# Moving the transfers that place the row-maximum shifts into the query stack from the sync queue to the scalar queue, with the planner's cost for that step adjusted

A Trainium2 kernel in raw Bass, reviewed for correctness before it was run.

## The reference

~~~python
import numpy as np
import jax
import jax.numpy as jnp
def _softmax(x, axis=-1):
    return jax.nn.softmax(x, axis=axis)
def _gelu(x):
    return jax.nn.gelu(x, approximate=True)
def _silu(x):
    return jax.nn.silu(x)
def _sigmoid(x):
    return jax.nn.sigmoid(x)
def _layernorm(x, axis=-1, eps=1e-05):
    m = jnp.mean(x, axis=axis, keepdims=True)
    v = jnp.var(x, axis=axis, keepdims=True)
    return (x - m) / jnp.sqrt(v + eps)
def _scatter_add(tgt, idx, src, axis=0):
    return tgt.at[idx].add(src)
def _segment_sum(src, seg, n):
    return jax.ops.segment_sum(src, seg, n)
kernel_name = 'mk_adaln_d1_jaxref_r8_b3495e'
def setup_inputs(seed: int=0):
    np.random.seed(seed)
    _w = jnp.asarray
    def _L0_attn_setup():
        import jax, jax.numpy as jnp
        import numpy as np
        NUM_GROUPS = 8
        key = jax.random.key(seed)
        k1, k2, k3, k4 = jax.random.split(key, 4)
        B, S, D = (1, 512, 128)
        hidden_states = jax.random.normal(k1, (B, S, D), dtype=jnp.float32)
        Wq = jax.random.normal(k2, (D, D), dtype=jnp.float32) * D ** (-0.5)
        Wk = jax.random.normal(k3, (D, D), dtype=jnp.float32) * D ** (-0.5)
        Wv = jax.random.normal(k4, (D, D), dtype=jnp.float32) * D ** (-0.5)
        return {'hidden_states': hidden_states, 'Wq': Wq, 'Wk': Wk, 'Wv': Wv}
    _L0_attn_in = _L0_attn_setup()
    def _L0_ffn_setup():
        import jax, jax.numpy as jnp
        import numpy as np
        TOP_P = 0.3
        key = jax.random.key(seed)
        k1, k2, k3, k4 = jax.random.split(key, 4)
        B, S, D, H, E = (4, 512, 128, 128, 8)
        x = jax.random.normal(k1, (B, S, D), dtype=jnp.float32)
        gate_W = jax.random.normal(k2, (E, D), dtype=jnp.float32) / np.float32(np.sqrt(D))
        expert_W = jax.random.normal(k3, (E, H, D), dtype=jnp.float32) / np.float32(np.sqrt(D))
        out_W = jax.random.normal(k4, (D, H), dtype=jnp.float32) / np.float32(np.sqrt(H))
        return {'x': x, 'gate_W': gate_W, 'expert_W': expert_W, 'out_W': out_W}
    _L0_ffn_in = _L0_ffn_setup()
    _L0_c = _w((lambda *s: np.random.randn(*s).astype(np.float32) * 0.05)(1, 128))
    _L0_wmod = _w((lambda *s: np.random.randn(*s).astype(np.float32) * 0.05)(128, 6 * 128) * 128 ** (-0.5))
    _d = {'L0_attn_hidden_states': _L0_attn_in['hidden_states'], 'L0_attn_Wq': _L0_attn_in['Wq'], 'L0_attn_Wk': _L0_attn_in['Wk'], 'L0_attn_Wv': _L0_attn_in['Wv'], 'L0_ffn_gate_W': _L0_ffn_in['gate_W'], 'L0_ffn_expert_W': _L0_ffn_in['expert_W'], 'L0_ffn_out_W': _L0_ffn_in['out_W'], 'L0_c': _L0_c, 'L0_wmod': _L0_wmod}
    _x0 = _d['L0_attn_hidden_states']
    _d['L0_attn_hidden_states'] = jax.random.normal(jax.random.fold_in(jax.random.key(seed), 1), (1, 2048, 128), dtype=_x0.dtype)
    del _x0
    return _d
def reference(L0_attn_hidden_states, L0_attn_Wq, L0_attn_Wk, L0_attn_Wv, L0_ffn_gate_W, L0_ffn_expert_W, L0_ffn_out_W, L0_c, L0_wmod):
    def _L0_attn_ref(hidden_states, Wq, Wk, Wv):
        import jax, jax.numpy as jnp
        import numpy as np
        NUM_GROUPS = 8
        B, S, D = hidden_states.shape
        H = NUM_GROUPS
        hd = D // H
        scale = hd ** 0.5
        q = (hidden_states @ Wq.T).reshape(B, S, H, hd).transpose(0, 2, 1, 3)
        k = (hidden_states @ Wk.T).reshape(B, S, H, hd).transpose(0, 2, 1, 3)
        v = (hidden_states @ Wv.T).reshape(B, S, H, hd).transpose(0, 2, 1, 3)
        scores = jnp.einsum('bhqd,bhkd->bhqk', q, k) / scale
        causal = jnp.tril(jnp.ones((S, S), dtype=bool))
        scores = jnp.where(causal[None, None], scores, jnp.float32(-jnp.inf))
        probs = jax.nn.softmax(scores, axis=-1)
        context = jnp.einsum('bhqk,bhkd->bhqd', probs, v)
        context = context.transpose(0, 2, 1, 3).reshape(B, S, D)
        return context
    def _L0_ffn_ref(x, gate_W, expert_W, out_W):
        import jax, jax.numpy as jnp
        import numpy as np
        TOP_P = 0.3
        B, S, D = x.shape
        E = gate_W.shape[0]
        N = B * S
        p = jax.nn.softmax(jnp.einsum('bsd,ed->bse', x, gate_W), axis=-1).reshape(N, E)
        tpi = (p > TOP_P).astype(jnp.int32)
        cnt = jnp.sum(tpi[:, :, None] == jnp.arange(E)[None, None, :], axis=1)
        scale = cnt.astype(x.dtype) * p
        x2 = x.reshape(N, D)
        h = jnp.einsum('nd,ehd->neh', x2, expert_W)
        final = jnp.einsum('neh,ne->nh', h, scale)
        out = jnp.einsum('nh,dh->nd', final, out_W).reshape(B, S, D)
        return out
    x = L0_attn_hidden_states
    mod = (_silu(L0_c) @ L0_wmod).reshape(L0_c.shape[0], 6, 1, -1)
    sa, ca, ga, sb, cb, gb = (mod[:, 0], mod[:, 1], mod[:, 2], mod[:, 3], mod[:, 4], mod[:, 5])
    ga = (2 * (ga >= 0) - 1) * jnp.maximum(jnp.abs(ga), 0.25)
    gb = (2 * (gb >= 0) - 1) * jnp.maximum(jnp.abs(gb), 0.25)
    h = _layernorm(x, axis=-1) * (1 + ca) + sa
    x = x + ga * _L0_attn_ref(h, L0_attn_Wq, L0_attn_Wk, L0_attn_Wv)
    h = _layernorm(x, axis=-1) * (1 + cb) + sb
    x = x + gb * _L0_ffn_ref(h, L0_ffn_gate_W, L0_ffn_expert_W, L0_ffn_out_W)
    return x
_drawn_inputs = setup_inputs
def setup_inputs(seed=0):
    import zlib
    import numpy as np
    out = dict(_drawn_inputs(seed))
    spreads = {}
    factors = {}
    for name, (base, spread) in spreads.items():
        noise = np.random.default_rng([zlib.crc32(name.encode()), seed]).standard_normal(out[name].shape)
        drawn = base * np.exp(spread * noise) if base else spread * noise
        out[name] = jnp.asarray(drawn.astype(out[name].dtype))
    for name, factor in factors.items():
        out[name] = (out[name] * factor).astype(out[name].dtype)
    return out
~~~

## The kernel before

This version passed the check below.

Parts that the change does not touch are left out, as marked.

~~~python
from contextlib import ExitStack
import concourse.bass as bass
from concourse import mybir
F32 = mybir.dt.float32
BF16 = mybir.dt.bfloat16
ALU = mybir.AluOpType
ACT = mybir.ActivationFunctionType
AX = mybir.AxisListType
P = 128
S, D = 2048, 128
NH = 8
HD = D // NH
NE = 8
TOP_P = 0.3
EPS = 1e-5
GATE_FLOOR = 0.25
NT = S // P
TG = 4
GROUP = TG * P
NG = S // GROUP
HALF = 4
BLOCKS = [(0, 4), (4, 4), (8, 4), (12, 2), (14, 2)]
NB = len(BLOCKS)
GATE_STEPS = 6
NI = 2 * NB
VW = 32
PRODUCTS = [(0, 0), (0, 1), (0, 2), (1, 0), (1, 1), (1, 2), (2, 0)]
NPR = len(PRODUCTS)
ROWS = NPR * HD
SHIFT_ROWS = 2
SCORE_SCALE = HD ** -0.5
MASKED = -(2.0 ** 100)
BANKS = 7
PROB_BUFS = 4
PREPARED_AFTER = {2: 1, 3: 2}
WARM = (11, 1, 2, 8)
FILL_TO_TAKE = 250
TAKE_TO_FILL = 360
ROWS_TO_SCORES = 1500
STACKS_TO_MAXIMA = 1800
PROBS_V_PASSES = 500
KEEP_PAIR = 50
FIRST_ROWS_EARLY = 300
BIAS = (0, 0, 0, 0, 400, 0)
BACKLOG = {"act": 0.45, "vec": 0.15, "pool": 0, "sp": 0}
BANK = 512
ACT_STAGES = {"spread", "weights", "ffn_weights", "norm_t", "values", "max_t", "scores", "norm2_t"}
VEC_STAGES = {"modulation", "expert_out", "project", "maxima", "context_t", "logits", "ffn"}
PAIR_STAGES = {"modulation", "maxima", "ffn"}
def item_batches():
    return [(n, j) for n in range(NI) for j in range(sum(BLOCKS[n // 2]))]
def score_width(n, j):
    first, tiles = BLOCKS[n // 2]
    return (tiles - max(0, j - first)) * P
def maxima_width(n, i, c):
    return min(BANK, (BLOCKS[n // 2][0] + i + 1) * P - c * BANK)
# ... lines 57 to 60 left out
def maxima_units(n):
    return [("maxima", n, i, e, c) for i in range(BLOCKS[n // 2][1]) for e in range(HALF // 2)
            for c in range(key_chunks(n))]
def token_stats(name, k):
# ... lines 65 to 68 left out
    return (token_stats("stats", g) + [("normalize", g), ("norm_t", g), ("project", g, 1), ("project", g, 0),
                                       ("middle", g, 1), ("middle", g, 0)] + stack_loads(g) + [("values", g)])
def finish(k):
    return (token_stats("stats2", k) + [("normalize2", k), ("norm2_t", k), ("logits", k), ("gate_shift", k)]
            + [("gate", k, m) for m in range(GATE_STEPS)] + [("ffn", k)])
def estimate(s, batches):
    kind = s[0]
    if kind == "scores":
        n, j = batches[s[1]]
        w = score_width(n, j) * HALF // score_slots(n)
        mask = [("pool", 600)] if j >= BLOCKS[n // 2][0] and s[2] == score_slots(n) - 1 else []
        return w / 2.4 + 3, [("act", w / 1.2 + 51)] + mask, 200
    if kind == "maxima":
        w = maxima_width(s[1], s[2], s[4])
        return w / 1.2 + 6 + (110 if s[4] == key_chunks(s[1]) - 1 else 0), [("vec", 2 * w * 1.042 + 65)], 200
    if kind == "probs_v":
        return score_width(*batches[s[1]]) * 4 / 2.4 + 80, [], PROBS_V_PASSES
    if kind == "middle":
        return 0, [("act", 520), ("pool", 1113) if s[1] else ("vec", 600)], 200
    if kind == "warm":
        return 213 * s[1], [], 0
    pe, takers, passes = {
        "silu": (0, [("vec", 1100)], 200), "spread_zeros": (0, [("pool", 2300)], 0),
        "spread_rows": (0, [("pool", 4400)], 0),
        "constants": (0, [("pool", 6800)], 0),
        "weights": (330, [("act", 370)], 200), "ffn_weights": (110, [("act", 220)], 200),
        "modulation": (440, [("vec", 470)], 200), "expert_out": (430, [("vec", 340)], 200),
        "gates": (0, [("vec", 1300)], 200), "spread": (640, [("act", 480)], 200),
        "tile_stats": (0, [("vec", 800)], 100), "mean_var": (0, [("vec", 300)], 100),
        "stats": (0, [("vec", 150), ("pool", 1000)], 200), "stats2": (0, [("vec", 150), ("pool", 1000)], 200),
        "normalize": (0, [("act", 1600)], 200), "normalize2": (0, [("act", 1600)], 200),
        "norm_t": (430, [("act", 620)], 200), "norm2_t": (430, [("act", 620)], 200),
        "project": (855, [("act", 480), ("vec", 600)], 200),
        "values": (860, [("act", 480)], 200),
        "max_reduce": (0, [("vec", 100)], 100), "max_high": (0, [("vec", 80)], 100),
        "max_sum": (0, [("vec", 90)], 100), "context_add": (0, [("vec", 350)], 100),
        "max_t": (220, [("act", 480), ("sp", 1200)], ROWS_TO_SCORES),
        "store": (0, [("sp", 1700)], 2400), "stack": (0, [("sp", 950)], 0), "context": (0, [("act", 480)], 200),
        "context_t": (430, [("vec", 650)], 200), "logits": (30, [("vec", 450)], 300),
        "gate_shift": (0, [("act", 200)], 200), "gate": (0, [("vec", 95)], 100),
        "ffn": (1720, [("vec", 2100)], 200)}[kind]
    if kind in ("context", "context_t", "context_add"):
        share = BLOCKS[s[1] // 2][1] / TG
    elif kind in ("tile_stats", "mean_var") and s[1] == "stats2":
        share = BLOCKS[s[2]][1] / TG
    elif kind in ("normalize2", "norm2_t", "ffn"):
        share = BLOCKS[s[1]][1] / TG
    else:
        share = 1
    return pe * share, [(engine, ns * share) for engine, ns in takers], passes
def plan():
    batches = item_batches()
    maxima = [maxima_units(n) for n in range(NI)]
    last_batch = {n: b for b, (n, _) in enumerate(batches)}
    fixed = [("warm", WARM[0]), ("spread_zeros",)] + token_stats("stats", 0)
    fixed += [("silu",), ("normalize", 0), ("weights",), ("modulation",), ("ffn_weights",), ("spread_rows",)]
    fixed += token_stats("stats", 1)
    fixed += [("gates",), ("warm", WARM[1]),
             ("norm_t", 0), ("warm", WARM[2]), ("project", 0, 1), ("project", 0, 0), ("constants",),
             ("middle", 0, 1), ("middle", 0, 0), ("normalize", 1), ("expert_out",), ("warm", WARM[3])]
    spreads = [("spread", h, qk) for h in range(NH) for qk in (1, 0)]
    by_pair = [[m for m in maxima[n] if m[3] == e] for n in range(2) for e in range(2)]
    fixed += spreads[0:4] + [("norm_t", 1)] + spreads[4:6]
    fixed += [("project", 1, 1), ("project", 1, 0), ("middle", 1, 1), ("middle", 1, 0)]
    for m, spread in zip(by_pair[0], spreads[6:8] + spreads[8:10]):
        fixed += [m, spread]
    fixed += stack_loads(1)[:1]
    for m, spread in zip(by_pair[1], spreads[10:12] + [("values", 0), ("values", 1)]):
        fixed += [m, spread]
    maxima_stream = by_pair[2] + spreads[12:16] + by_pair[3] + [m for n in range(2, NI) for m in maxima[n]]
    streams = [[], [(name, n) for n in range(NI) for name in ("max_reduce", "max_high", "max_sum", "max_t")],
               stack_loads(1)[1:] + prepare(2) + prepare(3), maxima_stream,
               [("probs_v", b) for b in range(len(batches))],
               [("scores", b, e) for b, (n, _) in enumerate(batches) for e in range(score_slots(n))]]
    before = {("tile_stats", "stats", g): ("max_sum", n) for g, n in PREPARED_AFTER.items()}
    for n in range(NI):
        before[("max_reduce", n)] = maxima[n][-1]
        before[("max_high", n)] = ("max_reduce", n)
        before[("max_sum", n)] = ("max_high", n)
        before[("max_t", n)] = ("max_sum", n)
        before[("context", n)] = ("probs_v", last_batch[n])
        before[("context_t", n)] = ("context", n)
# ... lines 151 to 156 left out
    order, banks, last_users = [], {}, {}
    done, now = {}, {"pe": 0.0, "act": 0.0, "vec": 0.0, "pool": 0.0, "sp": 0.0}
    empty = [0.0] * BANKS
    user = [None] * BANKS
    def ready(s):
        if s[0] == "scores":
            needs = [("max_t", batches[s[1]][0])] + ([("probs_v", s[1] - PROB_BUFS)] if s[1] >= PROB_BUFS else [])
        elif s[0] == "probs_v":
            n, j = batches[s[1]]
# ... lines 166 to 175 left out
        if s[0] == "stack":
            return max(done[needs[0]], now["sp"] - 500)
        late = STACKS_TO_MAXIMA if s[0] == "maxima" and chunk else 0
        return max([done[m] for m in needs] + [0.0]) + late
    def choose_banks(s):
        if s[0] in PAIR_STAGES:
            first = min(range(0, BANKS - 1, 2), key=lambda b: max(empty[b:b + 2]))
            return [first, first + 1]
        if s[0] in ACT_STAGES or s[0] in VEC_STAGES:
            def cost_of(b):
# ... lines 186 to 189 left out
    def place(s, start, used):
# ... lines 191 to 194 left out
        for engine, ns in takers:
            hears = FILL_TO_TAKE if on_pe or engine in ("pool", "sp") else 0
            now[engine] = end = max(now[engine], end + hears) + ns
            if engine not in ("pool", "sp"):
                taken_out = end
        banks[s] = used
# ... lines 201 to 227 left out
def block_kernel(nc, x_in, wq_in, wk_in, wv_in, gate_w_in, expert_w_in, out_w_in, c_in, wmod_in, out):
    steps, banks_of, last_users = plan()
    batches = item_batches()
    last_batch = {n: b for b, (n, _) in enumerate(batches)}
    act_slot = {s: k for k, s in enumerate([s for s in steps if s[0] in ACT_STAGES])}
    vec_slot = {s: k for k, s in enumerate([s for s in steps if s[0] in VEC_STAGES])}
    diagonal = [b for b, (n, j) in enumerate(batches) if j >= BLOCKS[n // 2][0]]
# ... lines 235 to 239 left out
    with ExitStack() as ctx:
        def sb(name, shape, dt):
            return ctx.enter_context(nc.sbuf_tensor(name, shape, dt))
        def sem(name):
            return ctx.enter_context(nc.semaphore(name))
        ps = ctx.enter_context(nc.psum_tensor("ps", [P, BANKS, BANK], F32))
        ctx_ps = ctx.enter_context(nc.psum_tensor("ctx_ps", [P, BANK], F32))
# ... lines 247 to 280 left out
        left = sb("left", [P, 2, GROUP], F32)
        q_stack = sb("q_stack", [P, NH, S], BF16)
        k_stack = sb("k_stack", [P, NH, S], BF16)
        v_aug = sb("v_aug", [P, NT, NH, VW], F32)
        part_max = sb("part_max", [P, 2, TG, HALF, NG], F32)
        neg_max = sb("neg_max", [P, TG * HALF], F32)
        max_piece = sb("max_piece", [P, 2, TG, SHIFT_ROWS, HALF], BF16)
        max_row = sb("max_row", [SHIFT_ROWS * HALF, 2, GROUP], BF16)
        spread = sb("spread", [P, 2, 3, NH, NPR, HD], BF16)
        probs = sb("probs", [P, PROB_BUFS, HALF, GROUP], F32)
        ctx_t = sb("ctx_t", [P, 2, GROUP], F32)
        ctx_norm = sb("ctx_norm", [P, TG, HALF * HD], F32)
        sum_inv = sb("sum_inv", [P, TG, HALF], F32)
        h2_t = sb("h2_t", [P, GROUP], F32)
        top = sb("top", [P, TG], F32)
# ... lines 296 to 304 left out
        scratch = nc.dram_tensor("piece_scratch", (3, 2, D, S), BF16, kind="Internal").ap()
# ... lines 306 to 312 left out
        act_filled = sem("act_filled")
        act_drained = sem("act_drained")
        vec_filled = sem("vec_filled")
        vec_drained = sem("vec_drained")
# ... lines 317 to 330 left out
        max_ready = sem("max_ready")
        max_in = [sem(f"max_in{n}") for n in range(NI)]
        masked = sem("masked")
        pv_done = sem("pv_done")
# ... lines 335 to 337 left out
        CONSTS = dict(ident=2, ones=3, half_neg=4, spread=5 + 2 * NPR, ident_bf=7 + 2 * NPR,
# ... lines 339 to 344 left out
            before = sum(norm_tiles[m][1] for m in range(k) if by_vec_norm[m] == by_vec_norm[k])
            engine.wait_ge(vec_normed if by_vec_norm[k] else act_normed, before + tiles)
        x_tiles = x_in.rearrange("b (t p) d -> p (b t) d", p=P)
        out_tiles = out.rearrange("b (t p) d -> p (b t) d", p=P)
        block = ctx.enter_context(nc.Block())
        @block.sync
        def _(sp):
            for g in range(NG):
                sp.dma_start(x_sb[:, TG * g:TG * g + TG, :],
                             x_tiles[:, TG * g:TG * g + TG, :]).then_inc(x_in_sem[g], 16)
                if g == 0:
                    for k, w in ((2, wv_in), (3, out_w_in)):
                        sp.dma_start(w_sb[:, k, :], w).then_inc(w_in, 16)
                    sp.dma_start(gate_w[:, :], gate_w_in).then_inc(w_in, 16)
            sp.dma_start(expert_w[:, :, :], expert_w_in[0:2].rearrange("e h d -> h e d")).then_inc(expert_in, 16)
            sp.wait_ge(const_ready, CONSTS["ones_row"])
            sp.dma_start(k_stack[ROWS:ROWS + SHIFT_ROWS, :, :],
                         ones_row[:, :].unsqueeze(1).broadcast_to([SHIFT_ROWS, NH, S])).then_inc(ones_in, 16)
            for step in steps:
                if step[0] == "store":
                    g = step[1]
                    cols = slice(g * GROUP, (g + 1) * GROUP)
                    for k in range(3):
                        sp.wait_ge(piece_ready[k], 2 * g + 2)
                        sp.dma_start(scratch[k, :, :, cols].rearrange("a p c -> p a c"),
                                     piece[k][:, :, cols]).then_inc(stored[g] if k < 2 else stored_lo[g], 16)
                elif step[0] == "stack":
                    _, g, r = step
                    cols = slice(g * GROUP, (g + 1) * GROUP)
                    sp.wait_ge(stored[g], 32)
                    if 2 in PRODUCTS[r]:
                        sp.wait_ge(stored_lo[g], 16)
                    for qk, stack in enumerate((q_stack, k_stack)):
                        sp.dma_start(stack[r * HD:(r + 1) * HD, :, cols],
                                     scratch[PRODUCTS[r][qk], qk, :, cols].rearrange("(h p) c -> p h c", p=HD)
                                     ).then_inc(stack_in[g], 16)
                elif step[0] == "max_t":
                    n = step[1]
                    (tile, tiles), first = BLOCKS[n // 2], HALF * (n % 2)
                    sp.wait_ge(act_drained, act_slot[step] + 1)
                    for a in range(SHIFT_ROWS):
                        sp.dma_start(q_stack[ROWS + a:ROWS + a + 1, first:first + HALF, tile * P:(tile + tiles) * P],
                                     max_row[HALF * a:HALF * (a + 1), n % 2, 0:tiles * P]).then_inc(max_in[n], 16)
                elif step[0] == "ffn":
                    first, tiles = BLOCKS[step[1]]
                    sp.wait_ge(vec_drained, vec_slot[step] + 1)
                    sp.dma_start(out_tiles[:, first:first + tiles, :],
                                 result[:, step[1] % 2, 0:tiles]).then_inc(out_stored[step[1]], 16)
            for k in range(NB):
                sp.wait_ge(out_stored[k], 16)
        @block.gpsimd
        def _(pool):
            pool.memset(ident[:, :], 0.0).then_inc(const_ready, 1)
            pool.wait_ge(const_ready, 1)
            pool.affine_select(out=ident[:, :], in_=ident[:, :], compare_op=ALU.not_equal, fill=1.0, base=0,
                               pattern=[[-1, P]], channel_multiplier=1).then_inc(const_ready, 1)
            pool.memset(ones[:, :], 1.0).then_inc(const_ready, 1)
            pool.memset(half_neg[:, :], -0.5).then_inc(const_ready, 1)
            for step in steps:
                if step[0] in ("stats", "stats2"):
                    k = norm_no[step]
                    if k == 0:
                        pool.wait_ge(const_ready, CONSTS["half_neg"])
                    pool.wait_ge(var_ready, k + 1)
                    if k >= 2:
                        wait_normed(pool, k - 2, norm_tiles[k - 2][1])
                    tiles = norm_tiles[k][1]
                    pool.tensor_tensor(rstd[:, k % 2, 0:tiles], var_eps[:, k % 2, 0:tiles], half_neg[:, 0:tiles],
                                       ALU.pow).then_inc(rstd_ready if by_vec_norm[k] else pool_order, 1)
                    if by_vec_norm[k]:
                        continue
                    pool.wait_ge(pool_order, k + 1 - sum(by_vec_norm[:k]))
                    pool.tensor_tensor(norm_shift[:, k % 2, 0:tiles], neg_mean[:, k % 2, 0:tiles],
                                       rstd[:, k % 2, 0:tiles], ALU.mult).then_inc(rstd_ready, 1)
                elif step[0] == "spread_zeros":
                    pool.memset(spread[:, :, :, :, :, :].rearrange("p a k h r d -> p (a k h r d)").bitcast(F32),
                                0.0).then_inc(const_ready, 1)
                elif step[0] == "spread_rows":
                    pool.wait_ge(const_ready, CONSTS["half_neg"] + 1)
# ... lines 424 to 448 left out
                elif step[0] == "scores" and step[1] in diagonal and step[2] == score_slots(batches[step[1]][0]) - 1:
                    b = step[1]
                    q0 = first_query(b)
                    part = probs[:, b % PROB_BUFS, :, q0:q0 + P]
                    pool.wait_ge(act_drained, act_slot[step] + 1)
                    pool.affine_select(out=part, in_=part, compare_op=ALU.is_ge, fill=0.0, base=0,
                                       pattern=[[0, HALF], [1, P]], channel_multiplier=-1).then_inc(masked, 1)
        @block.scalar
        def _(act):
            def drained(instruction):
                instruction.then_inc(act_drained, 1)
            act.dma_start(c_col[:, :], c_in.rearrange("a d -> d a")).then_inc(c_loaded, 16)
            act.dma_start(wmod[:, :, :], wmod_in.rearrange("d (s n) -> d s n", s=6)).then_inc(mod_in, 16)
# ... lines 462 to 465 left out
            for step in steps:
                if step in act_slot:
                    k = act_slot[step]
                    bank = ps[:, banks_of[step][0], :]
                    act.wait_ge(act_filled, k + 1)
                if step[0] == "scores":
                    _, b, e = step
                    n = batches[b][0]
                    q0, tiles = first_query(b), BLOCKS[n // 2][1]
                    heads = HALF // score_slots(n)
                    if b >= PROB_BUFS:
                        act.wait_ge(pv_done, b - PROB_BUFS + 1)
# ... lines 478 to 480 left out
                elif step[0] == "spread":
                    _, h, qk = step
                    drained(act.copy((q_stack, k_stack)[qk][0:ROWS, h, 0:GROUP], bank[0:ROWS, :]))
                elif step[0] == "weights":
                    drained(act.copy(w_t[:, :, :], bank[:, 0:3 * D].rearrange("p (w n) -> p w n", w=3)))
                elif step[0] == "ffn_weights":
                    act.copy(out_w_t[:, :], bank[:, 0:D])
                    drained(act.copy(gate_w_t[:, :], bank[:, D:D + NE]))
                elif step[0] in ("normalize", "normalize2") and not by_vec_norm[norm_no[("stats" + step[0][9:], step[1])]]:
                    k = norm_no[("stats" + step[0][9:], step[1])]
                    if k >= 2:
                        name, h = norms[k - 2]
                        act.wait_ge(act_filled, act_slot[("norm" + name[5:] + "_t", h)] + 1)
                    act.wait_ge(rstd_ready, k + 1)
                    first, tiles = norm_tiles[k]
                    for t in range(tiles):
                        act.activation(normed[:, k % 2, t, :], x_sb[:, first + t, :], ACT.Identity,
                                       scale=rstd[:, k % 2, t:t + 1],
                                       bias=norm_shift[:, k % 2, t:t + 1]).then_inc(act_normed, 1)
                elif step[0] == "middle":
                    _, g, qk = step
                    act.wait_ge(vec_drained, vec_slot[("project", g, qk)] + 1)
                    act.copy(piece[1][:, qk, g * GROUP:(g + 1) * GROUP], left[:, qk, :]).then_inc(piece_ready[1], 1)
                elif step[0] == "norm_t":
                    g = step[1]
                    act.wait_ge(vec_drained, vec_slot[("modulation",)] + 1)
                    drained(act.activation(h_t[:, g * GROUP:(g + 1) * GROUP], bank, ACT.Identity,
                                           scale=mod_col[:, 2:3], bias=mod_col[:, 0:1]))
                elif step[0] == "project":
                    _, g, qk = step
                    act.wait_ge(vec_filled, vec_slot[step] + 1)
                    act.copy(piece[0][:, qk, g * GROUP:(g + 1) * GROUP],
                             ps[:, banks_of[step][0], :]).then_inc(piece_ready[0], 1)
                elif step[0] == "values":
                    g = step[1]
                    act.wait_ge(const_ready, CONSTS["v_one"])
                    drained(act.copy(v_aug[:, TG * g:TG * g + TG, :, 0:HD],
                                     bank.rearrange("p (t h d) -> p t h d", t=TG, h=NH)))
                elif step[0] == "max_t":
                    n = step[1]
                    if n >= 2:
                        act.wait_ge(max_in[n - 2], 16 * SHIFT_ROWS)
                    tiles = BLOCKS[n // 2][1]
                    rows = bank.bitcast(BF16)[0:SHIFT_ROWS * HALF, 0:tiles * P]
                    drained(act.copy(max_row[:, n % 2, 0:tiles * P], rows))
                elif step[0] == "context":
                    n = step[1]
                    act.wait_ge(pv_done, last_batch[n] + 1)
                    if n >= 2:
                        act.wait_ge(vec_filled, vec_slot[("context_t", n - 2)] + 1)
                    queries = BLOCKS[n // 2][1] * P
                    act.copy(ctx_t[:, n % 2, 0:queries], ctx_ps[:, 0:queries]).then_inc(ctx_copied, 1)
                elif step[0] == "norm2_t":
                    g = step[1]
                    if g:
                        act.wait_ge(vec_filled, vec_slot[("ffn", g - 1)] + 1)
                    queries = BLOCKS[g][1] * P
                    drained(act.activation(h2_t[:, 0:queries], bank[:, 0:queries], ACT.Identity,
                                           scale=mod_col[:, 3:4], bias=mod_col[:, 1:2]))
                elif step[0] == "gate_shift":
                    g = step[1]
                    act.wait_ge(vec_drained, vec_slot[("logits", g)] + 1)
                    tiles = BLOCKS[g][1]
                    act.activation(gate_e[:, 0:tiles, :], shifted[:, 0:tiles, :], ACT.Exp).then_inc(gate_exp, 1)
        @block.vector
        def _(dve):
            chain = [0]
            made = {}
            def make(step, instruction):
                chain[0] += 1
                instruction.then_inc(vec_order, 1)
                made[step] = chain[0]
            def link(instruction):
                chain[0] += 1
                instruction.then_inc(vec_order, 1)
                dve.wait_ge(vec_order, chain[0])
            dve.memset(zeros[:, :], 0.0).then_inc(zeros_ready, 1)
            for step in steps:
                if step in vec_slot:
                    k = vec_slot[step]
                    banks = ps[:, banks_of[step][0]:banks_of[step][-1] + 1, :]
                    dve.wait_ge(vec_filled, k + 1)
# ... lines 563 to 567 left out
                elif step[0] == "tile_stats":
                    k = norm_no[step[1:]]
                    first, tiles = norm_tiles[k]
                    if step[1] == "stats":
                        dve.wait_ge(x_in_sem[step[2]], 16)
                    else:
                        dve.wait_ge(vec_order, made[("context_add", 2 * step[2] + 1)])
                    for t in range(tiles):
                        instruction = dve.bn_stats(bn[:, k % 2, t, :], x_sb[:, first + t, :])
                    make(step, instruction)
                elif step[0] == "mean_var":
# ... lines 579 to 592 left out
                elif step[0] in ("normalize", "normalize2") and by_vec_norm[norm_no[("stats" + step[0][9:], step[1])]]:
                    k = norm_no[("stats" + step[0][9:], step[1])]
                    if k >= 2:
                        name, h = norms[k - 2]
                        dve.wait_ge(act_filled, act_slot[("norm" + name[5:] + "_t", h)] + 1)
                    dve.wait_ge(rstd_ready, k + 1)
                    first, tiles = norm_tiles[k]
                    for t in range(tiles):
                        dve.tensor_scalar(normed[:, k % 2, t, :], x_sb[:, first + t, :], mean_var[:, k % 2, t, 0:1],
                                          rstd[:, k % 2, t:t + 1], ALU.subtract, ALU.mult).then_inc(vec_normed, 1)
                elif step[0] == "silu":
# ... lines 604 to 613 left out
                elif step[0] == "gates":
# ... lines 615 to 619 left out
                    link(dve.scalar_tensor_tensor(gates[:, :, :], gate_size[:, :, :], GATE_FLOOR, gate_sign[:, :, :],
                                                  ALU.max, ALU.mult))
                    dve.wait_ge(act_drained, act_slot[("weights",)] + 1)
                    dve.tensor_tensor(wv_gated[:, :], w_t[:, 2, :], gates[:, 0, :],
                                      ALU.mult).then_inc(gates_ready, 1)
# ... lines 625 to 639 left out
                elif step[0] == "max_reduce":
                    n = step[1]
                    tiles = BLOCKS[n // 2][1]
                    dve.wait_ge(vec_drained, vec_slot[maxima_units(n)[-1]] + 1)
                    make(step, dve.tensor_reduce(neg_max[:, 0:tiles * HALF],
                                                 part_max[:, n % 2, 0:tiles, :, 0:key_chunks(n)].rearrange(
                                                     "p i e c -> p (i e) c"), AX.X, ALU.max, negate=True))
                elif step[0] in ("max_high", "max_sum"):
                    n = step[1]
                    tiles = BLOCKS[n // 2][1]
                    whole = neg_max[:, 0:tiles * HALF].rearrange("p (i e) -> p i e", e=HALF)
                    pieces = max_piece[:, n % 2, 0:tiles]
                    if step[0] == "max_high":
                        dve.wait_ge(vec_order, made[("max_reduce", n)])
                        if n >= 2:
                            dve.wait_ge(act_filled, act_slot[("max_t", n - 2)] + 1)
                        make(step, dve.tensor_copy(pieces[:, :, 0, :], whole))
                    else:
# ... lines 658 to 660 left out
                elif step[0] == "context_t":
                    n = step[1]
                    tiles = BLOCKS[n // 2][1]
                    heads = banks[:, 0, 0:tiles * P].rearrange("p (t h v) -> p t h v", t=tiles, h=HALF)
                    link(dve.reciprocal(sum_inv[:, 0:tiles, :], heads[:, :, :, HD]))
                    dve.tensor_tensor(ctx_norm[:, 0:tiles, :].rearrange("p t (h d) -> p t h d", h=HALF),
                                      heads[:, :, :, 0:HD],
                                      sum_inv[:, 0:tiles, :].unsqueeze(3).broadcast_to([P, tiles, HALF, HD]),
                                      ALU.mult).then_inc(vec_drained, 1)
                elif step[0] == "context_add":
                    n = step[1]
                    (first, tiles), feature = BLOCKS[n // 2], (n % 2) * HALF * HD
                    dve.wait_ge(vec_drained, vec_slot[("context_t", n)] + 1)
                    part = x_sb[:, first:first + tiles, feature:feature + HALF * HD]
                    make(step, dve.tensor_tensor(part, part, ctx_norm[:, 0:tiles, :], ALU.add))
                elif step[0] == "logits":
# ... lines 677 to 708 left out
                elif step[0] == "ffn":
                    g = step[1]
                    first, tiles = BLOCKS[g]
                    dve.wait_ge(vec_order, made[("gate", g, GATE_STEPS - 1)])
                    if g >= 2:
                        dve.wait_ge(out_stored[g - 2], 16)
                    flat = banks.rearrange("p b (t e d) -> p (b t) e d", t=TG // 2, e=2)
                    for t in range(tiles):
                        instruction = dve.scalar_tensor_tensor(
                            result[:, g % 2, t, :], flat[:, t, 0, :], expert_scale[:, t, 0:1], x_sb[:, first + t, :],
                            ALU.mult, ALU.add)
                    link(instruction)
# ... lines 721 to 730 left out
        def _(pe):
            def wait_spread(h):
                pe.wait_ge(act_drained, act_slot[("spread", h, 0)] + 1)
            for step in steps:
                if step in act_slot:
                    bank = ps[:, banks_of[step][0], :]
                    filled = act_filled
                if step in vec_slot:
                    banks = ps[:, banks_of[step][0]:banks_of[step][-1] + 1, :]
                    filled = vec_filled
                by_act = [act_slot[s] + 1 for s in last_users[step] if s in act_slot]
                by_vec = [vec_slot[s] + 1 for s in last_users[step] if s in vec_slot]
                if by_act:
                    pe.wait_ge(act_drained, max(by_act))
                if by_vec:
                    pe.wait_ge(vec_drained, max(by_vec))
                last = None
                if step[0] == "scores":
                    _, b, e = step
                    n, j = batches[b]
                    (tile, tiles), q0 = BLOCKS[n // 2], first_query(b)
                    heads = HALF // score_slots(n)
                    if j == 0 and e == 0:
                        pe.wait_ge(max_in[n], 16 * SHIFT_ROWS)
                        if n == 0:
                            pe.wait_ge(ones_in, 16)
                    rows = ROWS + SHIFT_ROWS
                    for m in range(heads):
                        h = HALF * (n % 2) + heads * e + m
                        last = pe.matmul(bank[:, m * tiles * P + q0:(m + 1) * tiles * P],
                                         k_stack[0:rows, h, j * P:(j + 1) * P],
                                         q_stack[0:rows, h, tile * P + q0:(tile + tiles) * P],
                                         start=True, stop=True)
                elif step[0] == "maxima":
                    _, n, i, e, c = step
                    tile = BLOCKS[n // 2][0] + i
                    g = tile // TG
                    if g and i == 0:
                        pe.wait_ge(stack_in[g], 16 * 2 * NPR)
                    width = maxima_width(n, i, c)
                    for m in range(2):
                        h = HALF * (n % 2) + 2 * e + m
                        if g == 0 and i == 0:
                            wait_spread(h)
                        last = pe.matmul(banks[:, m, 0:width], q_stack[0:ROWS, h, tile * P:(tile + 1) * P],
                                         k_stack[0:ROWS, h, c * BANK:c * BANK + width],
                                         start=True, stop=c < g)
                    if c == g:
# ... lines 779 to 782 left out
                elif step[0] == "probs_v":
                    b = step[1]
                    n, j = batches[b]
                    first, tiles = BLOCKS[n // 2]
                    q0, queries = first_query(b), tiles * P
                    pe.wait_ge(act_drained, act_slot[("scores", b, score_slots(n) - 1)] + 1)
                    if b in diagonal:
                        pe.wait_ge(masked, masks_until(b))
                    if j % TG == 0 and j // TG == first // TG:
                        pe.wait_ge(act_drained, act_slot[("values", j // TG)] + 1)
                    if j == 0 and n:
                        pe.wait_ge(ctx_copied, n)
                    for e in range(HALF):
                        last = pe.matmul(ctx_ps[VW * e:VW * e + VW, q0:queries], v_aug[:, j, HALF * (n % 2) + e, :],
                                         probs[:, b % PROB_BUFS, e, q0:queries], start=(j == 0),
# ... lines 798 to 826 left out
                elif step[0] == "expert_out":
                    pe.wait_ge(expert_in, 16)
                    pe.wait_ge(act_drained, act_slot[("ffn_weights",)] + 1)
                    for m in range(2):
                        last = pe.matmul(banks[:, 0, m * D:(m + 1) * D], expert_w[:, m, :], out_w_t[:, :],
# ... lines 832 to 837 left out
                elif step[0] == "project":
                    _, g, qk = step
                    pe.wait_ge(act_drained, act_slot[("norm_t", g)] + 1)
                    last = pe.matmul(banks[:, 0, :], w_t[:, qk, :], h_t[:, g * GROUP:(g + 1) * GROUP],
                                     start=True, stop=True)
# ... lines 843 to 861 left out
                elif step[0] == "logits":
                    g = step[1]
                    pe.wait_ge(act_drained, act_slot[("norm2_t", g)] + 1)
                    for t in range(BLOCKS[g][1]):
                        last = pe.matmul(banks[:, 0, t * NE:(t + 1) * NE], h2_t[:, t * P:(t + 1) * P], gate_w_t[:, :],
# ... lines 867 to 875 left out
_INS = ["L0_attn_hidden_states", "L0_attn_Wq", "L0_attn_Wk", "L0_attn_Wv", "L0_ffn_gate_W", "L0_ffn_expert_W",
        "L0_ffn_out_W", "L0_c", "L0_wmod"]
def kernel(**inputs):
# ... lines 879 to 883 left out
    for name in _INS:
        a = np.ascontiguousarray(inputs[name])
        arrays[f"in_{name}"] = a
        args.append(nc.dram_tensor(f"in_{name}", a.shape, mybir.dt.from_np(a.dtype), kind="ExternalInput").ap())
    out = nc.dram_tensor("out_x", (1, S, D), F32, kind="ExternalOutput").ap()
# ... lines 889 to 892 left out
~~~

## The change

The negated row maxima are transposed into PSUM, copied by the scalar engine into `max_row`, and moved by two small DMAs into rows 112 and 113 of `q_stack`, where the score matmuls pick them up as a shift. Those DMAs used to wait their turn on the sync queue behind the piece stores and stack loads. The change has the scalar engine issue them itself, directly after its own copy, so that scores can start sooner. The planner's estimate for `max_t` drops the sync-engine cost and charges the scalar engine 680 ns instead of 480.

~~~diff
--- before.py
+++ after.py
@@ -101,9 +101,9 @@
         "project": (855, [("act", 480), ("vec", 600)], 200),
         "values": (860, [("act", 480)], 200),
         "max_reduce": (0, [("vec", 100)], 100), "max_high": (0, [("vec", 80)], 100),
         "max_sum": (0, [("vec", 90)], 100), "context_add": (0, [("vec", 350)], 100),
-        "max_t": (220, [("act", 480), ("sp", 1200)], ROWS_TO_SCORES),
+        "max_t": (220, [("act", 680)], ROWS_TO_SCORES),
         "store": (0, [("sp", 1700)], 2400), "stack": (0, [("sp", 950)], 0), "context": (0, [("act", 480)], 200),
         "context_t": (430, [("vec", 650)], 200), "logits": (30, [("vec", 450)], 300),
         "gate_shift": (0, [("act", 200)], 200), "gate": (0, [("vec", 95)], 100),
         "ffn": (1720, [("vec", 2100)], 200)}[kind]
@@ -377,15 +377,8 @@
                     for qk, stack in enumerate((q_stack, k_stack)):
                         sp.dma_start(stack[r * HD:(r + 1) * HD, :, cols],
                                      scratch[PRODUCTS[r][qk], qk, :, cols].rearrange("(h p) c -> p h c", p=HD)
                                      ).then_inc(stack_in[g], 16)
-                elif step[0] == "max_t":
-                    n = step[1]
-                    (tile, tiles), first = BLOCKS[n // 2], HALF * (n % 2)
-                    sp.wait_ge(act_drained, act_slot[step] + 1)
-                    for a in range(SHIFT_ROWS):
-                        sp.dma_start(q_stack[ROWS + a:ROWS + a + 1, first:first + HALF, tile * P:(tile + tiles) * P],
-                                     max_row[HALF * a:HALF * (a + 1), n % 2, 0:tiles * P]).then_inc(max_in[n], 16)
                 elif step[0] == "ffn":
                     first, tiles = BLOCKS[step[1]]
                     sp.wait_ge(vec_drained, vec_slot[step] + 1)
                     sp.dma_start(out_tiles[:, first:first + tiles, :],
@@ -519,11 +512,15 @@
                 elif step[0] == "max_t":
                     n = step[1]
                     if n >= 2:
                         act.wait_ge(max_in[n - 2], 16 * SHIFT_ROWS)
-                    tiles = BLOCKS[n // 2][1]
+                    (tile, tiles), first = BLOCKS[n // 2], HALF * (n % 2)
                     rows = bank.bitcast(BF16)[0:SHIFT_ROWS * HALF, 0:tiles * P]
                     drained(act.copy(max_row[:, n % 2, 0:tiles * P], rows))
+                    act.wait_ge(act_drained, act_slot[step] + 1)
+                    for a in range(SHIFT_ROWS):
+                        act.dma_start(q_stack[ROWS + a:ROWS + a + 1, first:first + HALF, tile * P:(tile + tiles) * P],
+                                      max_row[HALF * a:HALF * (a + 1), n % 2, 0:tiles * P]).then_inc(max_in[n], 16)
                 elif step[0] == "context":
                     n = step[1]
                     act.wait_ge(pv_done, last_batch[n] + 1)
                     if n >= 2:
~~~

## The check

The check is the build for the chip, then a run in the instruction-level simulator with its race detector on. The run must end, and the outputs must be finite and agree with the reference within bounds. The ways it can end:

A. it passes
B. a data race: two accesses to the same memory (SBUF, PSUM or DRAM) that nothing orders, a PSUM bank conflict among them
C. a semaphore race: a wait that different increments can meet, or an increment or clear that is not ordered with a wait and can change what the wait sees
D. deadlock or hang: instructions wait on each other for ever, whether the build finds the cycle, the simulator stops, or the run times out
E. NaN or inf turns up in an output or on the way
F. wrong values: finite, but they differ from the reference by more than the check allows
G. a read of memory that was never written or still holds another tile's data, or an access out of bounds
H. the build refuses the kernel: no space, an operand or instruction that the hardware rules do not allow, or a check of the builder such as low-precision accumulation
I. the chip stops the program with an error

## The review, before the run

**RAW on `max_row`, the first risk.** The scalar engine writes it with `act.copy(max_row[:, n % 2, 0:tiles * P], rows)`, and a DMA now issued from the same engine reads it. Program order alone would not be enough, because the sequencer can dispatch a DMA while the copy is still in flight. The code has `act.wait_ge(act_drained, act_slot[step] + 1)` in between.

That count holds. `act_slot` numbers the `ACT_STAGES` steps in plan order, and the scalar engine walks the same list. Each `ACT_STAGES` branch visible in the listing calls `drained` once per step, and `ffn_weights` does so only on its second copy. The `scores` branch is partly hidden and unchanged. The copy for slot k therefore brings the semaphore to k+1. All increments come from one engine in order, so no other increment can meet the wait early. The wait needs only an instruction already issued ahead of it, so it cannot hang.

**WAR on `max_row`.** The buffer has two slots, `n % 2`. Item n writes the slot that item n-2's DMAs read, after `act.wait_ge(max_in[n - 2], 16 * SHIFT_ROWS)`. Each `max_in[n]` receives two DMAs of 16, which is 32, and the wait asks for 32. Both transfers must land in full, so a partial count cannot pass. The DMAs of n-2 were issued earlier on the same queue with no later dependency, so there is no cycle.

**`q_stack` rows 112 and 113.** Each of the 10 items writes its own half of the heads and its own tile columns, once. The stack loads and the `spread` copies touch rows 0 to 111 only, and maxima read `0:ROWS`. Scores read 114 rows after `pe.wait_ge(max_in[n], 16 * SHIFT_ROWS)` at `j == 0 and e == 0`. Later batches of the item follow on the in-order PE. The ones rows in `k_stack` still have `ones_in`.

**Ordering that the sync queue used to lend.** Stores wait for `piece_ready`, stack loads wait for `stored` and `stored_lo`, and output stores wait for `vec_drained`. None relied on the removed `act_drained` wait. The PE waits directly for `stack_in[g]` at 16·2·7 = 224, so it did not need history carried through `max_in`.

**Legality.** The Trainium skill's page on DMA says that SP and ACT both issue hardware-generated DMAs, and ACT already loads `c_col` and `wmod` this way. The access patterns are unchanged: four source partitions of 256 or 512 bf16 into one partition by four heads. There is no cast and no PSUM operand. `tile`, `tiles` and `first` are unpacked in the new branch before use.

**PSUM.** The bank is released by the same `drained` copy as before. The DMAs read SBUF only, so the extra time does not hold a bank.

**Plan order, the place that deserves the least trust.** Dropping `("sp", 1200)` makes `now["sp"]` advance less. Stack loads, scores and finish steps can therefore move in the list, and banks can be assigned differently. Bank waits are rebuilt from `last_users`, and slot counts from the new list.

Every engine walks one list, so a hang from the changed order needs a wait on a later entry. The visible chains prevent that: `max_reduce`, `max_high`, `max_sum` and `max_t` are linked in `before`; scores need `max_t`, and `probs_v` of four batches earlier; `context` needs the last `probs_v`.

The part not fully visible is how `prepare(3)` may interleave with `finish(0)`. There the two-slot norm buffers and the running `var_ready` count rely on the order of the `mean_var` and `stats` steps. Indices come from the realised list (`norm_no`), and each stream keeps its own internal order, so a modest shift should remain consistent. `part_max` reuse depends on `max_reduce` of n-2 preceding maxima of n. Removing delay from that stream makes this no worse.

**Numerics.** The arithmetic, the data and the bf16 shift pieces are the same. No element becomes newly unwritten.

Chances: A 89, B 3, C 1, D 3, E 0.5, F 1.5, G 0.5, H 1, I 0.5.

Forecast: A.

## The result

The version passed the check. It also gave the right result on a Trainium2 chip.

## Which parts matter

Each of these was run through the same check:

- the change without its part at lines 105 to 105 (from `"max_t": (220, [("act", 480), ("sp", 1200)], ROWS_TO_SCORES),`) of the kernel before: passed the check
- the change without its part at lines 381 to 387 (from `elif step[0] == "max_t":`) of the kernel before: failed with a data race ("RaceCondition: Single-core race (core 0) / WRITE(q_stack) without proper synchronization with prior op WRITE(q_stack) that updates max_in0 to 16, but this WRITE only waited on max_in0 >= 0. Both are SDMA packets (numbered per (queue, engine) ring, over the whole run, in the order their producers registered them): prior is packets on HWDGE queue of SP (qSPDynamicHW) engines 0,1,2,3 (#18 on engine 0); current is packets on HWDGE queue of Activation (qActDynamicHW) engines 0,1,2,3 (#4 on engine 0): different DMA queues, and nothing but a waited semaphore or")
- the change without its part at lines 523 to 526 (from `tiles = BLOCKS[n // 2][1]`) of the kernel before: deadlocked ("DeadlockException: Deadlock detected! / simulate(): machine quiescent with 33 timeline(s) still parked — deadlock: /   core 0 I-1597: parked on SemWait { wait: SyncWait { sync_type: semaphore, id: 112, ant_name: Some("vec_filled"), wait_mode: sem_ge_imm, wait_value: Some(19), wait_reg: None }, receive_overhead_ns: 7 }")

## Why

**Moving the issue to another engine has two halves, and the runs show each is needed.** With the scalar-engine DMAs added but the sync branch kept, the check failed with "WRITE(q_stack) without proper synchronization with prior op WRITE(q_stack)". Both queues then write the same shift rows of item 0 and nothing orders them. The message says the second write "only waited on max_in0 >= 0". The new branch's `act.wait_ge(act_drained, act_slot[step] + 1)` orders its DMA after the copy, not after another queue's DMA. With the sync branch deleted, each item has one writer again.

**With the sync branch removed and nothing put in its place, the simulated run deadlocked.** `max_in[n]` then has no visible increment left. On the PE, the first batch of an item's scores stands at `pe.wait_ge(max_in[n], 16 * SHIFT_ROWS)`. `max_t` of item 0 is earlier in the list, and it was the step that should have raised `max_in[0]`. PE work later in the list cannot be issued. The one parked wait printed, on `vec_filled` at 19, fits an engine waiting for such later PE work. Which step it belongs to is not shown.

**`max_row`, read after write.** The copy's `drained(...)` raises `act_drained`, and the wait for `act_slot[step] + 1` precedes the DMA. The Trainium skill's page "PSUM — Partial Sum Buffer" says the sequencer waits only for earlier instructions to be dispatched, not completed. Program order alone would therefore let the DMA read the row while the copy is still writing it. Leaving out that wait was not run.

**`max_row`, used again.** The buffer has two slots, `n % 2`. Before the copy of item n, `act.wait_ge(max_in[n - 2], 16 * SHIFT_ROWS)` asks for 32, and two DMAs give 16 each. The value matters: the race message shows these DMAs on engines 0, 1, 2 and 3. The Trainium skill's page "DMA: Bandwidth & Descriptors" says that with k engines the issuing sequencer adds the other 16 − k at once. Two DMAs can thus bring the semaphore to 24 before any data lands, so a wait for 16 would prove nothing. That slip was not run.

**Shift rows to scores.** The same total of 32 gates the PE at `j == 0 and e == 0`. Later batches of the item follow on the PE in program order. Rows 0 to 111 belong to the `stack` loads and `spread` copies, and rows 112 and 113 to these DMAs.

**Plan order.** The new cost `("act", 680)` is only an estimate. With the old estimate kept and the DMAs moved, the check passed, and the full change passed too. The planner line is therefore not what makes the version correct. Slot counts come from `act_slot` and bank waits from `last_users`, both derived from whatever list the planner returns.

**Not settled.** The runs do not show whether the two estimates gave different lists, nor whether the kernel became faster. Parts of `plan()` are left out above, so its safety for other cost values is not shown.

## On a chip

The version also gave the right result on a Trainium2 chip, so nothing was left failing there. A simulator pass alone leaves open real DMA landing times; for these DMAs the wait for the full 32 covers them, by the completion-count rule given above. How the moved DMAs change the run time on the chip rests on nothing shown.

## The review in hindsight

The forecast was right. The deciding step was the one on `max_row`: it took `act.wait_ge(act_drained, act_slot[step] + 1)` as the order between the copy and the DMA, then counted 16·2 = 32 for reuse. The deadlock and race runs confirm that some queue must issue these DMAs and that, with the waits as written, the sync and scalar queues must not both do so; neither run tested the two `max_row` waits.

One passage was thinner. For the plan order the review wrote that "Removing delay from that stream makes this no worse", which is an argument about a scheduler only partly printed. The passing run with the old estimate and the passing full version support the conclusion for these two cost settings, but not the general claim.

The count could also have gone one step further. The source spans four partitions and the destination four heads, so each DMA uses four engines and 24 of the 32 increments can arrive before any data. That shows why the full total is needed.

## What to carry to other kernels

When a DMA moves to another issuing queue, check both halves: the old issuer must be gone, or two queues write the same bytes, unordered unless a wait orders them, and the new one must raise every semaphore the old one raised, or its waiters park for ever. If the new issuer is also the engine that produces the data, look for a wait on the producer's completion between the two, since program order covers only dispatch. When several DMAs in flight together share a semaphore, check that the wait asks for their full sum and that no further DMA can raise that semaphore before the wait is met, unless its issuer has first waited for them.
